# A change to a kernel

A Trainium2 kernel in Tile for eight cores. Each change is traced through the code before it is run; then its result is given, and at the end why.

## The inputs

From the reference program:

~~~python
kernel_name = 'mk_seq_preln_d1_jaxref_r4_01d07f'
~~~

The reference program's inputs, by name, type and shape, before any split over the cores:

~~~text
L0_attn_x: bfloat16 [16, 512, 256]
L0_attn_W_in: bfloat16 [768, 256]
L0_attn_W_out: bfloat16 [256, 384]
L0_attn_A_log: bfloat16 [384, 8]
L0_attn_B: bfloat16 [384, 8]
L0_attn_C: bfloat16 [384, 8]
L0_attn_ln_in_g: bfloat16 [256]
L0_attn_ln_in_b: bfloat16 [256]
L0_attn_ln_out_g: bfloat16 [256]
L0_attn_ln_out_b: bfloat16 [256]
L0_ffn_w1: bfloat16 [8, 1024, 256]
L0_ffn_w2: bfloat16 [8, 256, 512]
L0_ffn_router_w: bfloat16 [8, 256]
~~~

## The kernel

This version passes the check below.

~~~python
from concourse import mybir
import concourse.bass as bass
from concourse.dve_ops import TENSOR_MUL_SAT
from concourse.libnrt import PhysicalAddress
from concourse.replica_groups import get_dma_mask_from_physical, logical_to_physical_core_id
F32 = mybir.dt.float32
BF = mybir.dt.bfloat16
FH = mybir.dt.float16
U16 = mybir.dt.uint16
I32 = mybir.dt.int32
OP = mybir.AluOpType
AF = mybir.ActivationFunctionType
AX = mybir.AxisListType
D = 256
DI = 384
NG = 24
YS = 64.0
EPS = 1e-5
LN001 = -4.605170185988091
LN09 = -0.10536051565782628
TANH5 = 0.9999092042625951
def input_shard_spec():
    return {"L0_attn_x": (("core_a", "core_b", "hbm"), None, None)}
def kernel(tc, ins, outs):
    nc = tc.nc
    v, s, g, t = nc.vector, nc.scalar, nc.gpsimd, nc.tensor
    out = outs[0]
    x_d = ins["L0_attn_x"][:, :, :].flatten_outer_dims()
    with (
        tc.sbuf_pool(name="cst", bufs=1) as cp,
        tc.sbuf_pool(name="wrk", bufs=2) as wp,
        tc.psum_pool(name="ps", bufs=1) as pp,
    ):
        fctx = tc.sbuf_pool(name="front", bufs=1)
        fp = fctx.__enter__()
        keep = ("big", "every", "x2", "xb", "z2", "pos", "pw", "cnt0", "cnt1", "cnt2", "cnt3", "ixs0", "ixs1", "ixs2", "ixs3", "idb", "idh", "fin", "woutT", "gof",
                "rwT", "jr", "jm", "neghalf", "tri", "ones", "sel16", "e256", "rmp")
        def ct(shape, dt, name):
            return (cp if name in keep else fp).tile(shape, dt, name=name, tag=name)
        x = ct([128, 8, D], BF, "x")
        xv = x_d.rearrange("(c j) d -> c j d", j=8)
        nc.sync.dma_start(x[:, 0:4, :], xv[:, 0:4, :])
        nc.sync.dma_start(x[:, 4:8, :], xv[:, 4:8, :])
        winT = ct([128, 2, 768], BF, "winT")
        nc.sync.dma_start_transpose(winT[:], ins["L0_attn_W_in"][:, :])
        woutT = ct([128, 3, D], BF, "woutT")
        nc.sync.dma_start_transpose(woutT[:], ins["L0_attn_W_out"][:, :])
        big = ct([128, 5, 8192], FH, "big")
        w1v = [big[:, q, :].bitcast(BF).rearrange("p (e k f) -> p e k f", e=4, k=2) for q in (0, 2)]
        w2T = big[:, 4, :].bitcast(BF).rearrange("p (e m d) -> p e m d", e=8, m=4)
        for e in range(8):
            nc.sync.dma_start_transpose(w1v[e // 4][:, e % 4, :, :], ins["L0_ffn_w1"][e])
            nc.sync.dma_start_transpose(w2T[:, e, :, :], ins["L0_ffn_w2"][e])
        every = ct([128, 4, 8, 512], BF, "every")
        evf = every[:].rearrange("p q r f -> p (q r f)")
        def yv(q, a, n):
            return big[:, q, a : a + n]
        par = ct([16, 3, NG, 8], BF, "par")
        for i, n in enumerate(("L0_attn_A_log", "L0_attn_B", "L0_attn_C")):
            s.dma_start(par[:, i, :, :], ins[n][:, :].rearrange("(g p) d -> p g d", p=16))
        gb = ct([128, 2, 2], BF, "gb")
        for i, n in enumerate(("L0_attn_ln_in_g", "L0_attn_ln_in_b")):
            s.dma_start(gb[:, i, :], ins[n][:].rearrange("(k p) -> p k", p=128))
        rw = ct([8, D], BF, "rw")
        s.dma_start(rw[:], ins["L0_ffn_router_w"][:, :])
        gob = ct([128, 2, D], BF, "gob")
        for i, n in enumerate(("L0_attn_ln_out_g", "L0_attn_ln_out_b")):
            s.dma_start(gob[:, i, :], ins[n][:].unsqueeze(0).to_broadcast([128, D]))
        ramp = ct([128, 128], F32, "ramp")
        g.iota(ramp[:], [[1, 128]], base=0, channel_multiplier=-1, allow_small_or_imprecise_dtypes=True)
        idh = ct([128, 128], FH, "idh")
        v.tensor_scalar(idh[:], ramp[:], 0.0, None, OP.is_equal)
        idb = ct([128, 128], BF, "idb")
        v.tensor_scalar(idb[:], ramp[:], 0.0, None, OP.is_equal)
        neghalf = ct([128, 8], F32, "neghalf")
        v.memset(neghalf[:], -0.5)
        gbf = ct([128, 2, 2], F32, "gbf")
        v.tensor_copy(gbf[:], gb[:])
        st1 = ct([128, 8, 6], F32, "st1")
        mv1 = ct([128, 8, 2], F32, "mv1")
        vv = ct([128, 8], F32, "vv")
        r1 = ct([128, 8], F32, "r1")
        nm1 = ct([128, 8], F32, "nm1")
        for j in range(8):
            v.bn_stats(st1[:, j, :], x[:, j, :])
            v.bn_aggr(mv1[:, j, :], st1[:, j, :])
            if j % 4 == 3:
                hs = slice(j - 3, j + 1)
                v.tensor_scalar(vv[:, hs], mv1[:, hs, 1], 1.0 + EPS, EPS * EPS, OP.mult, OP.add)
                g.tensor_tensor(r1[:, hs], vv[:, hs], neghalf[:, hs], OP.pow)
                v.scalar_tensor_tensor(nm1[:, hs], mv1[:, hs, 0], -1.0, r1[:, hs], OP.mult, OP.mult)
        xh = yv(3, 6144, 2048).rearrange("p (j d) -> p j d", j=8)
        for j in range(8):
            if j % 2:
                s.activation(xh[:, j, :], x[:, j, :], AF.Identity, scale=r1[:, j : j + 1], bias=nm1[:, j : j + 1])
            else:
                v.tensor_scalar(xh[:, j, :], x[:, j, :], r1[:, j : j + 1], nm1[:, j : j + 1], OP.mult, OP.add)
        xnT = yv(1, 6144, 2048).rearrange("p (k j c) -> p k j c", k=2, j=8)
        for h in range(2):
            for k in range(2):
                pT = pp.tile([128, 4, 128], FH, name="pT", tag="dy"[(h + k) % 2])
                for jj4 in range(4):
                    t.transpose(pT[:, jj4, :], xh[:, 4 * h + jj4, k * 128 : (k + 1) * 128], idh[:])
                o = xnT[:, k, 4 * h : 4 * h + 4, :]
                if h == 0:
                    s.activation(o, pT[:], AF.Identity, scale=gbf[:, 0, k : k + 1], bias=gbf[:, 1, k : k + 1])
                else:
                    v.tensor_scalar(o, pT[:], gbf[:, 0, k : k + 1], gbf[:, 1, k : k + 1], OP.mult, OP.add)
        r3 = ramp[:].rearrange("q (a b) -> q a b", b=16)
        eq = ct([128, 8, 16], F32, "eq")
        v.tensor_scalar(eq[:], r3, 0.0, None, OP.is_equal)
        dlt = ct([128, 16], F32, "dlt")
        v.tensor_reduce(dlt[:], eq[:].rearrange("q a b -> q b a"), AX.X, OP.add)
        jm = ct([128, 8], F32, "jm")
        v.tensor_reduce(jm[:], eq[:], AX.X, OP.add)
        jr = ct([128, 8], F32, "jr")
        g.iota(jr[:], [[1, 8]], base=0, channel_multiplier=0, allow_small_or_imprecise_dtypes=True)
        jj = ct([128, 8], F32, "jj")
        jcol = ct([128, 1], F32, "jcol")
        v.tensor_tensor(jj[:], jm[:], jr[:], OP.mult)
        v.tensor_reduce(jcol[:], jj[:], AX.X, OP.add)
        sg = ct([128, 8], F32, "sg")
        v.memset(sg[:], 1.0)
        v.memset(sg[:, 1::2], -1.0)
        ram2 = ct([128, 15, 16], F32, "ram2")
        g.iota(ram2[:], [[-16, 15], [1, 16]], base=112, channel_multiplier=-1, allow_small_or_imprecise_dtypes=True)
        eqr = ct([128, 15, 16], FH, "eqr")
        v.tensor_scalar(eqr[:], ram2[:], 0.0, None, OP.is_equal)
        sgp = ct([128, 1], F32, "sgp")
        v.tensor_tensor(jj[:], jm[:], sg[:], OP.mult)
        v.tensor_reduce(sgp[:], jj[:], AX.X, OP.add)
        m7 = ct([128, 1], F32, "m7")
        v.tensor_scalar(m7[:], jcol[:], -1.0, 7.0, OP.mult, OP.add)
        jp1 = ct([128, 8], F32, "jp1")
        v.tensor_scalar(jp1[:], jr[:], 1.0, None, OP.add)
        tri = ct([128, 128], BF, "tri")
        v.tensor_scalar(tri[:], ramp[:], 0.0, None, OP.is_gt)
        ones = ct([128, 128], BF, "ones")
        v.memset(ones[:], 1.0)
        sel16 = ct([128, 128], F32, "sel16")
        v.tensor_copy(sel16[:].rearrange("c (a b) -> c a b", b=16), dlt[:].unsqueeze(1).to_broadcast([128, 8, 16]))
        e256 = ct([128, 8], F32, "e256")
        v.tensor_scalar(e256[:], jr[:], 256.0, -1.0, OP.mult, OP.add)
        rmp = ct([128, 256], FH, "rmp")
        g.iota(rmp[:], [[1, 256]], base=0, channel_multiplier=0, allow_small_or_imprecise_dtypes=True)
        sel = ct([16, 128], BF, "sel")
        v.tensor_copy(sel[:].rearrange("p (j q) -> p j q", q=16), idb[0:16, 0:16].unsqueeze(1).to_broadcast([16, 8, 16]))
        pA = pp.tile([128, 512], F32, name="pA", tag="g0")
        pB = pp.tile([128, 512], F32, name="pB", tag="g1")
        pf = par[:].rearrange("p i g d -> p (i g d)")
        t.matmul(pA[:, 0:384], sel[:], pf[:, 0:384], start=True, stop=True)
        t.matmul(pB[:, 0:192], sel[:], pf[:, 384:576], start=True, stop=True)
        lnd = ct([128, NG, 8], F32, "lnd")
        v.tensor_scalar(lnd[:].rearrange("q g d -> q (g d)"), pA[:, 0:192], LN001, 0.0, OP.max, OP.min)
        v.tensor_scalar(lnd[:], lnd[:], LN09, None, OP.add)
        bw = ct([128, NG, 8], F32, "bw")
        wv = ct([128, NG, 8], F32, "wv")
        s.activation(bw[:].rearrange("q g d -> q (g d)"), pA[:, 192:384], AF.Copy, scale=0.1 * YS)
        v.tensor_tensor(wv[:].rearrange("q g d -> q (g d)"), bw[:].rearrange("q g d -> q (g d)"), pB[:, 0:192], OP.mult)
        def dmul(eng, dst, vals, msk):
            return eng.tensor_tensor(
                dst.rearrange("q g (a p) -> q (g a) p", p=16),
                vals[:].rearrange("q g a -> q (g a)").unsqueeze(2).to_broadcast([128, NG * 8, 16]),
                msk[:].unsqueeze(1).to_broadcast([128, NG * 8, 16]),
                OP.mult,
            )
        dltL = ct([128, 16], F32, "dltL")
        v.tensor_scalar(dltL[:], dlt[:], sgp[:], -1.0, OP.mult, OP.mult)
        eL = ct([128, NG, 8], F32, "eL")
        s.activation(eL[:], lnd[:], AF.Exp, scale=m7[:])
        Lm = yv(1, 0, 3072).rearrange("p (g c) -> p g c", g=NG)
        dmul(g, Lm, eL, dltL)
        tmp = ct([128, NG, 8], F32, "tmp")
        lnds = ct([128, NG], F32, "lnds")
        wds = ct([128, NG], F32, "wds")
        jmb = jm[:].unsqueeze(1).to_broadcast([128, NG, 8])
        v.tensor_tensor(tmp[:], lnd[:], jmb, OP.mult)
        v.tensor_reduce(lnds[:], tmp[:], AX.X, OP.add)
        v.tensor_tensor(tmp[:], wv[:], jmb, OP.mult)
        v.tensor_reduce(wds[:], tmp[:], AX.X, OP.add)
        e3 = ct([128, NG, 8], F32, "e3")
        v.tensor_tensor(e3[:], lnds[:].unsqueeze(2).to_broadcast([128, NG, 8]), jp1[:].unsqueeze(1).to_broadcast([128, NG, 8]), OP.mult)
        s.activation(e3[:], e3[:], AF.Exp)
        d8 = ct([128, NG], F32, "d8")
        v.tensor_copy(d8[:], e3[:, :, 7])
        D8 = evf[:, 0:3072].bitcast(FH).rearrange("p (g c) -> p g c", g=NG)
        s.activation(D8, d8[:].unsqueeze(2).to_broadcast([128, NG, 128]), AF.Copy)
        v.memset(D8.rearrange("q g (b c) -> q g b c", b=2)[:, :, :, 0], 0.0)
        v.tensor_tensor(e3[:], e3[:], wds[:].unsqueeze(2).to_broadcast([128, NG, 8]), OP.mult)
        sgn = ct([128, 8], F32, "sgn")
        v.tensor_scalar(sgn[:], sg[:], -1.0, None, OP.mult)
        v.tensor_tensor(e3[:], e3[:], sgn[:].unsqueeze(1).to_broadcast([128, NG, 8]), OP.mult)
        W3 = yv(1, 3072, 3072).rearrange("p (g c) -> p g c", g=NG)
        w3_ins = dmul(g, W3, e3, dlt)
        ek = ct([128, NG, 8], F32, "ek")
        s.activation(ek[:], lnd[:], AF.Exp, scale=jcol[:])
        v.tensor_tensor(ek[:], ek[:], wv[:], OP.mult)
        kv = ct([128, NG], F32, "kv")
        v.tensor_reduce(kv[:], ek[:], AX.X, OP.add)
        kf = ct([128, NG], FH, "kf")
        v.tensor_scalar(kf[:], kv[:], sgp[:], None, OP.mult)
        pk = pp.tile([128, 8, NG], F32, name="pk", tag="u1")
        for a in range(8):
            t.matmul(pk[:, a, :], eqr[:, 7 - a : 15 - a, :].rearrange("q a b -> q (a b)"), kf[:], start=True, stop=True)
        kv2 = ct([128, NG, 8], F32, "kv2")
        v.tensor_copy(kv2[:].rearrange("q g a -> q a g"), pk[:])
        Km = yv(3, 0, 3072).rearrange("p (g c) -> p g c", g=NG)
        dmul(v, Km, kv2, dlt)
        om = ct([128, NG, 8], F32, "om")
        s.activation(om[:], lnd[:], AF.Exp)
        ab = ct([128, NG, 8], F32, "ab")
        s.activation(ab[:], bw[:], AF.Abs)
        aw = ct([128, NG, 8], F32, "aw")
        s.activation(aw[:], wv[:], AF.Abs)
        sc = ct([128, NG], F32, "sc")
        fl = ct([128, NG, 9], BF, "fl")
        bad = ct([1, 1], I32, "bad")
        def check_clips():
            g.tensor_scalar(om[:], om[:], -1.0, 1.0, OP.mult, OP.add)
            v.reciprocal(om[:], om[:])
            g.tensor_tensor(ab[:], ab[:], om[:], OP.mult)
            g.tensor_scalar(fl[:, :, 0:8], ab[:], 10.0 * 0.1 * YS, None, OP.is_gt)
            g.tensor_tensor(aw[:], aw[:], om[:], OP.mult)
            v.tensor_reduce(sc[:], aw[:], AX.X, OP.add)
            g.tensor_scalar(fl[:, :, 8], sc[:], YS, None, OP.is_gt)
            pfl = pp.tile([1, 216], F32, name="pfl", tag="y")
            t.matmul(pfl[:], ones[:, 0:1], fl[:].rearrange("q g d -> q (g d)"), start=True, stop=True)
            cntb = ct([1, 1], F32, "cntb")
            v.tensor_reduce(cntb[:], pfl[:], AX.X, OP.add)
            v.tensor_scalar(bad[:], cntb[:], 1.0, None, OP.min)
        pR = pp.tile([128, 2, 8], BF, name="pR", tag="u0")
        rwT = ct([128, 2, 8], BF, "rwT")
        for k in range(2):
            t.transpose(pR[:, k, :], rw[:, k * 128 : (k + 1) * 128], idb[0:8, 0:8])
        v.tensor_copy(rwT[:], pR[:])
        gof = ct([128, D], F32, "gof")
        v.tensor_copy(gof[:], gob[:, 0, :])
        X = evf[:, 6144:9216].bitcast(FH).rearrange("p (g j c) -> p g j c", g=NG, j=8)
        T = evf[:, 9216:12288].bitcast(FH).rearrange("p (g j c) -> p g j c", g=NG, j=8)
        xT = yv(3, 3072, 3072).rearrange("p (g c) -> p g c", g=NG)
        Z = ct([128, 8, NG, 16], FH, "Z")
        def inproj(blk):
            gs = slice(8 * blk, 8 * blk + 8)
            for off in (0, 384):
                for hj in range(2):
                    ps = pp.tile([128, 4, 128], F32, name="ps", tag="%s%d" % ("gu"[off // 384], hj))
                    for i in range(4):
                        for k in range(2):
                            t.matmul(
                                ps[:, i, :], xnT[:, k, 4 * hj + i, :],
                                winT[:, k, off + 128 * blk : off + 128 * blk + 128], start=(k == 0), stop=(k == 1),
                            )
                    i_ = ps[:].rearrange("c j (g p) -> c g j p", p=16)
                    if off == 0:
                        v.tensor_scalar(X[:, gs, 4 * hj : 4 * hj + 4, :], i_, 5.0, -5.0, OP.min, OP.max)
                    else:
                        s.activation(T[:, gs, 4 * hj : 4 * hj + 4, :], i_, AF.Tanh)
            Tf = T[:, gs].rearrange("c g j p -> c (g j p)")
            v.tensor_scalar(Tf, Tf, TANH5, -TANH5, OP.min, OP.max)
            pT2 = pp.tile([128, 8, 128], FH, name="pT2", tag="d")
            for gg in range(8):
                t.transpose(pT2[:, gg, :], X[:, 8 * blk + gg, :, :].rearrange("c j p -> c (j p)"), idh[:])
            s.activation(xT[:, gs, :], pT2[:], AF.Copy)
        def ssm(q):
            pu = pp.tile([128, 512], F32, name="pu", tag="a%d" % (q % 2))
            for gg in range(4):
                gi = q * 4 + gg
                t.matmul(pu[:, gg * 128 : gg * 128 + 128], Lm[:, gi, :], xT[:, gi, :], start=True, stop=True)
            S = wp.tile([128, 513], FH, name="S", tag="S")
            v.tensor_tensor_scan(
                S[:, 1:513], D8[:, q * 4 : q * 4 + 4, :].rearrange("q g c -> q (g c)"), pu[:], 0.0, OP.mult, OP.add,
            )
            v.memset(S[:, 0:512].rearrange("q (a c) -> q a c", c=64)[:, :, 0], 0.0)
            py = pp.tile([128, 512], F32, name="py", tag=("y", "u1")[q % 2])
            for gg in range(4):
                gi = q * 4 + gg
                t.matmul(py[:, gg * 128 : gg * 128 + 128], xT[:, gi, :], Km[:, gi, :], start=True, stop=False)
                t.matmul(py[:, gg * 128 : gg * 128 + 128], S[:, gg * 128 : gg * 128 + 128], W3[:, gi, :], start=False, stop=True)
            v.tensor_tensor(
                Z[:, :, q * 4 : q * 4 + 4, :].rearrange("c j g p -> c g j p"),
                py[:].rearrange("c (g j p) -> c g j p", g=4, j=8), T[:, q * 4 : q * 4 + 4, :, :], OP.mult,
            )
        def stepwise():
            xs = yv(1, 0, 6144).rearrange("p (j g b c) -> p j g b c", j=8, g=6, b=2)[0:16]
            dec = ct([16, NG, 8], F32, "dec")
            s.activation(dec[:], lnd[0:16], AF.Exp)
            v.tensor_scalar(dec[:], dec[:], -1.0, None, OP.mult)
            b01 = ct([16, NG, 8], F32, "b01")
            v.tensor_scalar(b01[:], par[:, 1], 0.1, None, OP.mult)
            cf = ct([16, NG, 8], F32, "cf")
            v.tensor_copy(cf[:], par[:, 2])
            hst = ct([16, 6, 2, 8], F32, "hst")
            inc = ct([16, 6, 2, 8], F32, "inc")
            yst = ct([16, 6, 2], F32, "yst")
            for gq in range(4):
                gs = slice(6 * gq, 6 * gq + 6)
                for j in range(8):
                    nc.sync.dma_start(out=xs[:, j].rearrange("p g b c -> p g (b c)"), in_=xT[16 * j : 16 * j + 16, gs, :])
                v.memset(hst[:], 0.0)
                def over_b(w):
                    return w[:, gs, :].unsqueeze(2).to_broadcast([16, 6, 2, 8])
                with tc.For_i(0, 64, 1) as i:
                    for j in range(8):
                        xj = xs[:, j, :, :, bass.ds(i, 1)]
                        v.tensor_tensor(inc[:], xj.to_broadcast([16, 6, 2, 8]), over_b(b01), OP.mult)
                        v.tensor_tensor(hst[:], hst[:], over_b(dec), OP.mult)
                        v.tensor_tensor(hst[:], hst[:], inc[:], OP.add)
                        v.tensor_scalar(hst[:], hst[:], 5.0, -5.0, OP.min, OP.max)
                        v.tensor_tensor(inc[:], hst[:], over_b(cf), OP.mult)
                        v.tensor_reduce(yst[:], inc[:], AX.X, OP.add)
                        v.tensor_scalar(yst[:], yst[:], 5.0, -5.0, OP.min, OP.max)
                        v.tensor_scalar(xj, yst[:].unsqueeze(3), YS, None, OP.mult)
                for j in range(8):
                    nc.sync.dma_start(out=xT[16 * j : 16 * j + 16, gs, :], in_=xs[:, j].rearrange("p g b c -> p g (b c)"))
            for q in range(6):
                pyt = pp.tile([128, 4, 128], FH, name="pyt", tag="y")
                for gg in range(4):
                    t.transpose(pyt[:, gg, :], xT[:, 4 * q + gg, :], idh[:])
                v.tensor_tensor(
                    Z[:, :, q * 4 : q * 4 + 4, :].rearrange("c j g p -> c g j p"),
                    pyt[:].rearrange("c g (j p) -> c g j p", p=16), T[:, q * 4 : q * 4 + 4, :, :], OP.mult,
                )
        for blk in range(3):
            inproj(blk)
            ssm(2 * blk)
            ssm(2 * blk + 1)
        with tc.issue_after(w3_ins.ins if hasattr(w3_ins, "ins") else w3_ins):
            check_clips()
        flag = nc.values_load(
            bad[0:1, 0:1], min_val=0, max_val=1, skip_runtime_bounds_check_because="a count clamped to 1",
        )
        with tc.If(flag > 0):
            stepwise()
        xb = ct([128, 8, D], F32, "xb")
        with tc.issue_after(w3_ins.ins if hasattr(w3_ins, "ins") else w3_ins):
            g.tensor_tensor(xb[:], x[:], gob[:, 1, :].unsqueeze(1).to_broadcast([128, 8, D]), OP.add)
            for a, b in ((12288, 16384), (3072, 6144)):
                g.memset(evf[:, a:b], 0.0)
        x2 = xb
        z2 = ct([128, 8, D], FH, "z2")
        pos = ct([128, 8, 8], F32, "pos")
        pw = ct([128, 8, 2], F32, "pw")
        cnt = [ct([1, 16], I32, "cnt%d" % h) for h in range(2)]
        ixs = [ct([128, 33], U16, "ixs%d" % h) for h in range(4)]
        for h in range(4):
            v.memset(ixs[h][:, 32:33], 0)
        def wt(shape, dt, name):
            return wp.tile(shape, dt, name=name, tag=name)
        def bc(ap, shape):
            return ap.to_broadcast(shape)
        def attn_out(h):
            js = [2 * h, 2 * h + 1]
            oc = wt([128, 2, D], F32, "oc")
            po = pp.tile([128, 2, D], F32, name="po", tag="gu"[h % 2] + "0")
            for i, j in enumerate(js):
                pz = pp.tile([128, 3, 128], FH, name="pz", tag="a%d" % (j % 2))
                for k in range(3):
                    t.transpose(pz[:, k, :], Z[:, j, 8 * k : 8 * k + 8, :].rearrange("c g p -> c (g p)"), idh[:])
                zT = wt([128, 3, 128], FH, "zT")
                s.activation(zT[:], pz[:], AF.Copy)
                for k in range(3):
                    t.matmul(po[:, i, :], zT[:, k, :], woutT[:, k, :], start=(k == 0), stop=(k == 2))
            v.tensor_scalar(oc[:], po[:], 5.0 * YS, -5.0 * YS, OP.min, OP.max)
            st = wt([128, 2, 6], F32, "st")
            mv = wt([128, 2, 2], F32, "mv")
            for i in range(2):
                v.bn_stats(st[:, i, :], oc[:, i, :])
                v.bn_aggr(mv[:, i, :], st[:, i, :])
            va = wt([128, 2], F32, "va")
            v.tensor_scalar(va[:], mv[:, :, 1], EPS * YS * YS, None, OP.add)
            ro = wt([128, 2], F32, "ro")
            g.tensor_tensor(ro[:], va[:], neghalf[:, 0:2], OP.pow)
            st2 = wt([128, 2, 6], F32, "st2")
            mv2 = wt([128, 2, 2], F32, "mv2")
            nm = wt([128, 2], F32, "nm")
            v.scalar_tensor_tensor(nm[:], mv[:, :, 0], -1.0, ro[:], OP.mult, OP.mult)
            for i in range(2):
                s.activation(oc[:, i, :], oc[:, i, :], AF.Identity, scale=ro[:, i : i + 1], bias=nm[:, i : i + 1])
            g.tensor_tensor(oc[:], oc[:], gof[:].unsqueeze(1).to_broadcast([128, 2, D]), OP.mult)
            x2h = x2[:, 2 * h : 2 * h + 2, :]
            v.tensor_tensor(x2h, oc[:], x2h, OP.add)
            for i, j in enumerate(js):
                v.bn_stats(st2[:, i, :], x2[:, j, :])
                v.bn_aggr(mv2[:, i, :], st2[:, i, :])
            va2 = wt([128, 2], F32, "va2")
            v.tensor_scalar(va2[:], mv2[:, :, 1], EPS, None, OP.add)
            r2 = wt([128, 2], F32, "r2")
            g.tensor_tensor(r2[:], va2[:], neghalf[:, 0:2], OP.pow)
            nm2 = wt([128, 2], F32, "nm2")
            v.scalar_tensor_tensor(nm2[:], mv2[:, :, 0], -1.0, r2[:], OP.mult, OP.mult)
            pz2 = pp.tile([128, 2, 2, 128], FH, name="pz2", tag="dy"[h % 2])
            for i, j in enumerate(js):
                s.activation(z2[:, j, :], x2[:, j, :], AF.Identity, scale=r2[:, i : i + 1], bias=nm2[:, i : i + 1])
                for k in range(2):
                    t.transpose(pz2[:, i, k, :], z2[:, j, k * 128 : k * 128 + 128], idh[:])
            z2T = wt([128, 2, 2, 128], FH, "z2T")
            s.activation(z2T[:], pz2[:], AF.Copy)
            if h % 2 == 0:
                pl_[0] = pp.tile([128, 144], F32, name="rt", tag="gu"[(h // 2) % 2] + "1")
                pl_[1] = pl_[0][:, 0:32].rearrange("c (j e) -> c j e", e=8)
            for i in range(2):
                for k in range(2):
                    t.matmul(pl_[1][:, 2 * (h % 2) + i, :], z2T[:, i, k, :], rwT[:, k, :], start=(k == 0), stop=(k == 1))
        pl_ = [None, None]
        def router(q):
            lg = wt([128, 4, 8], F32, "lg")
            v.tensor_copy(lg[:], pl_[1])
            mx = wt([128, 4, 8], F32, "mx")
            mi = wt([128, 4, 8], U16, "mi")
            for i in range(4):
                v.max(mx[:, i, :], lg[:, i, :])
                v.max_index(mi[:, i, :], mx[:, i, :], lg[:, i, :])
            mk = wt([128, 2, 4, 8], F32, "mk")
            mif = wt([128, 2, 4], F32, "mif")
            v.tensor_copy(mif[:], mi[:, :, 0:2].rearrange("c j k -> c k j"))
            v.tensor_tensor(
                mk[:].rearrange("c k j e -> c (k j) e"), jr[:].unsqueeze(1).to_broadcast([128, 8, 8]),
                mif[:].rearrange("c k j -> c (k j)").unsqueeze(2).to_broadcast([128, 8, 8]), OP.is_equal,
            )
            msk = wt([128, 4, 8], BF, "msk")
            v.tensor_tensor(msk[:], mk[:, 0], mk[:, 1], OP.add)
            m4 = msk[:].rearrange("c (h i) e -> c h i e", i=2)
            pp1 = pl_[0][:, 32:80]
            rk = pp1[:, 0:32].rearrange("c (h i e) -> c h i e", h=2, i=2)
            for i in range(2):
                t.matmul(pp1[:, 32:48].rearrange("c (h e) -> c h e", h=2), ones[:], m4[:, :, i, :], start=(i == 0), stop=(i == 1))
            t.matmul(rk[:, :, 0, :], tri[:], m4[:, :, 0, :], start=True, stop=True)
            t.matmul(rk[:, :, 1, :], ones[:], m4[:, :, 0, :], start=True, stop=False)
            t.matmul(rk[:, :, 1, :], tri[:], m4[:, :, 1, :], start=False, stop=True)
            v.tensor_scalar(cnt[q][:], pp1[0:1, 32:48], 1.0, None, OP.max)
            pr = wt([128, 4, 8], F32, "pr")
            p4 = pos[:, 4 * q : 4 * q + 4, :]
            ph = p4.rearrange("c j e -> c (j e)")
            v.scalar_tensor_tensor(pr[:].rearrange("c j e -> c (j e)"), pp1[:, 0:32], 1.0, msk[:].rearrange("c j e -> c (j e)"), OP.add, OP.mult)
            v.tensor_scalar(ph, pr[:].rearrange("c j e -> c (j e)"), -1.0, None, OP.add)
            v.tensor_tensor(pr[:], pr[:], e256[:].unsqueeze(1).to_broadcast([128, 4, 8]), OP.add)
            ix = wt([128, 2, 4], F32, "ix")
            v.tensor_tensor(mk[:], mk[:], pr[:].unsqueeze(1).to_broadcast([128, 2, 4, 8]), OP.mult)
            v.tensor_reduce(ix[:].rearrange("c k j -> c (k j)"), mk[:].rearrange("c k j e -> c (k j) e"), AX.X, OP.add)
            ixm = wt([128, 8, 8], F32, "ixm")
            v.tensor_tensor(
                ixm[:], ix[:].rearrange("c k j -> c (k j)").unsqueeze(2).to_broadcast([128, 8, 8]),
                jm[:].unsqueeze(1).to_broadcast([128, 8, 8]), OP.mult,
            )
            pi = pl_[0][:, 80:144].rearrange("c (k h m) -> c k h m", k=2, h=2)
            t.matmul(pl_[0][:, 80:144], sel16[:], ixm[:].rearrange("c a m -> c (a m)"), start=True, stop=True)
            for hh in range(2):
                v.tensor_copy(ixs[2 * q + hh][:, 0:32].rearrange("c (k m) -> c k m", k=2), pi[:, :, hh, :])
            dl = wt([128, 4, 8], F32, "dl")
            v.tensor_tensor(dl[:], mx[:], bc(mx[:, :, 0:1], [128, 4, 8]), OP.subtract)
            th = wt([128, 4, 8], F32, "th")
            s.activation(th[:], dl[:], AF.Tanh, scale=0.5)
            den = wt([128, 4, 8], F32, "den")
            v.tensor_scalar(den[:], th[:], -1.0, 1.0, OP.mult, OP.add)
            v.reciprocal(den[:], den[:])
            ex = wt([128, 4, 8], F32, "ex")
            v.tensor_scalar(ex[:], th[:], 1.0, None, OP.add)
            v.tensor_tensor(ex[:], ex[:], den[:], OP.mult)
            sm = wt([128, 4], F32, "sm")
            v.tensor_reduce(sm[:], ex[:], AX.X, OP.add)
            v.reciprocal(sm[:], sm[:])
            v.tensor_tensor(pw[:, 4 * q : 4 * q + 4, :], ex[:, :, 0:2], sm[:].unsqueeze(2).to_broadcast([128, 4, 2]), OP.mult)
        fin = cp.tile([128, 8, D], BF, name="fin")
        ET = mybir.EngineType
        why = "counts of 256 tokens, at least 1"
        sh = {}
        engs = ((t, ET.PE), (v, ET.DVE), (s, ET.Activation))
        nv = {}
        def counts(h):
            for eng, et in engs:
                _, nv[et, h] = nc.values_load_multi_w_load_instructions(
                    cnt[h // 2][0:1, 8 * (h % 2) : 8 * (h % 2) + 8], engines=[et], min_val=1, max_val=256,
                    skip_runtime_bounds_check_because=why,
                )
        def shapes(h, e):
            for eng, et in engs:
                one = (1, nv[et, h][e])
                if eng is t:
                    shp = [[one]]
                elif eng is v:
                    shp = [[one], [one, (256, 2)], [one, (264, 2)]]
                else:
                    shp = [[one, (256, 2)], [one, (264, 2)], [(2, nv[et, h][e]), (1, 2)]]
                sh[et, h, e] = [eng.shape_register(3 * e + q) for q in range(len(shp))]
                eng.move_shape(sh[et, h, e], shp)
        def Yq(h):
            return big[:, 1 + 2 * (h % 2), 0:4096]
        ohs, zds, a1s = {}, {}, {}
        def onehot(h, e):
            if e == 0:
                counts(h)
            shapes(h, e)
            oh = wp.tile([128, 2, 256], BF, name="oh", tag="oh%d" % (e % 2))
            r = sh[ET.DVE, h, e][0]
            for i in range(2):
                v.tensor_scalar(
                    oh[:, i, :].shape_from_register(r), rmp[:].shape_from_register(r),
                    pos[:, 2 * h + i, e : e + 1], None, OP.is_equal,
                )
            ohs[h, e] = oh
        def disp(h, e):
            pd = pp.tile([128, 2, 256], F32, name="pd", tag="d")
            r = sh[ET.PE, h, e][0]
            oh = ohs[h, e]
            for k in range(2):
                for i in range(2):
                    t.matmul(
                        pd[:, k, :].shape_from_register(r), z2[:, 2 * h + i, k * 128 : k * 128 + 128],
                        oh[:, i, :].shape_from_register(r), start=(i == 0), stop=(i == 1),
                    )
            zd = wp.tile([128, 2, 256], BF, name="zd", tag="zd")
            r = sh[ET.Activation, h, e][0]
            s.activation(zd[:].shape_from_register(r), pd[:].shape_from_register(r), AF.Copy)
            zds[h, e] = zd
        def w1(h, e):
            zd = zds[h, e]
            r = sh[ET.PE, h, e][0]
            ra = sh[ET.Activation, h, e]
            rd = sh[ET.DVE, h, e]
            for mm in range(2):
                pg = pp.tile([128, 2, 256], F32, name="pg", tag="g%d" % mm)
                pu = pp.tile([128, 2, 256], F32, name="pu", tag="u%d" % mm)
                for p_, off in ((pg, 0), (pu, 512)):
                    for m2 in range(2):
                        o = off + (2 * mm + m2) * 128
                        for k in range(2):
                            t.matmul(
                                p_[:, m2, :].shape_from_register(r), w1v[e // 4][:, e % 4, k, o : o + 128],
                                zd[:, k, :].shape_from_register(r), start=(k == 0), stop=(k == 1),
                            )
                si = wp.tile([128, 2, 264], FH, name="si", tag="si")
                s.activation(si[:, :, 0:256].shape_from_register(ra[1]), pg[:].shape_from_register(ra[0]), AF.Silu)
                a1 = wp.tile([128, 2, 256], BF, name="a1", tag="a1%d" % mm)
                v.custom_op(
                    TENSOR_MUL_SAT, out=a1[:].shape_from_register(rd[1]), in0=pu[:].shape_from_register(rd[1]),
                    in1=si[:, :, 0:256].shape_from_register(rd[2]), s0=3.0e38, s1=-3.0e38,
                )
                a1s[h, e, mm] = a1
        def w2(h, e):
            py = pp.tile([128, 2, 256], F32, name="py", tag="y")
            r = sh[ET.PE, h, e][0]
            for hh in range(2):
                for m in range(4):
                    t.matmul(
                        py[:, hh, :].shape_from_register(r), w2T[:, e, m, hh * 128 : hh * 128 + 128],
                        a1s[h, e, m // 2][:, m % 2, :].shape_from_register(r), start=(m == 0), stop=(m == 3),
                    )
            r = sh[ET.Activation, h, e]
            Y = Yq(h).rearrange("p (e n q) -> p e q n", e=8, q=2)
            s.activation(Y[:, e].shape_from_register(r[2]), py[:].shape_from_register(r[0]), AF.Copy)
        Gs = {}
        def gather(h):
            Gs[h] = wt([128, 516], F32, "G")
            g.indirect_copy(Gs[h][:], Yq(h).bitcast(F32), ixs[h][:], i_know_this_is_slow=True)
        def combine(h):
            Gh = Gs[h][:].bitcast(FH).rearrange("p (n q) -> p n q", q=2)
            for i in range(2):
                j = 2 * h + i
                pc = pp.tile([128, 2, 2, 128], F32, name="pc", tag="a%d" % i)
                for k in range(2):
                    for hh in range(2):
                        o = k * 256 + i * 128
                        t.matmul(pc[:, k, hh, :], Gh[:, o : o + 128, hh], idh[:], start=True, stop=True)
                f1 = wt([128, D], F32, "f1")
                v.scalar_tensor_tensor(f1[:], pc[:, 0].rearrange("c a b -> c (a b)"), pw[:, j, 0:1], x2[:, j, :], OP.mult, OP.add)
                v.scalar_tensor_tensor(fin[:, j, :], pc[:, 1].rearrange("c a b -> c (a b)"), pw[:, j, 1:2], f1[:], OP.mult, OP.add)
        def moe():
            seq = [(h, e) for h in range(4) for e in range(8)]
            onehot(*seq[0])
            disp(*seq[0])
            onehot(*seq[1])
            for i, (h, e) in enumerate(seq):
                if i + 1 < 32:
                    disp(*seq[i + 1])
                if i + 2 < 32:
                    onehot(*seq[i + 2])
                w1(h, e)
                if i:
                    w2(*seq[i - 1])
                if h and e == 0:
                    gather(h - 1)
                if h and e == 5:
                    combine(h - 1)
                    send(h - 1)
            w2(3, 7)
            gather(3)
            combine(3)
            send(3)
        def send(h):
            mine = fin[:, 2 * h : 2 * h + 2, :].rearrange("c j d -> c (j d)")
            if h == 0:
                cc.wait_entry_barrier(synchronizes=[fin[:]])
            for arm in tc.SwitchCoreId([ET.Pool], n=128):
                rank = arm.logical % 8
                root = arm.logical - rank
                me, dst = [logical_to_physical_core_id(q) for q in (arm.logical, root)]
                pa = PhysicalAddress.from_phys(dst)
                if rank:
                    cc.remote_dma(
                        every[:, h, rank, :], mine, remote_sem=cc.sems[h], pid=pa.pnc, routing_id=pa.rid,
                        dma_engine_mask=get_dma_mask_from_physical(me, dst),
                    )
                else:
                    n = sum(get_dma_mask_from_physical(logical_to_physical_core_id(root + q), dst).bit_count() for q in range(1, 8))
                    cc.wait_inc(cc.sems[h], n, acquire=[every[:, h, 1:8, :]])
            ov = out[:, :, :].flatten_outer_dims().rearrange("(r c j) d -> c r j d", r=8, j=8)[:, :, 2 * h : 2 * h + 2, :]
            nc.sync.dma_start(out=ov[:, 0], in_=mine.rearrange("c (j d) -> c j d", j=2))
            nc.sync.dma_start(out=ov[:, 1:8], in_=every[:, h, 1:8, :].rearrange("c r (j d) -> c r j d", j=2))
        with tc.collective(replica_groups=[list(range(8))], shared_outs=[every[:]], sems=4) as cc:
            for q in range(2):
                attn_out(2 * q)
                attn_out(2 * q + 1)
                router(q)
            with tc.manual_schedule(engines={ET.PE, ET.Activation, ET.DVE}):
                moe()
        fctx.__exit__(None, None, None)
~~~

## The check

Each version is built for the chip and then run in the instruction-level simulator with its race detector on. The run must end, and the outputs must be finite and agree with the reference within bounds. A version can fail by a data race, a semaphore race, a deadlock, NaN or inf, wrong values, a read of memory that it has not written, or a refusal by the build. The simulator fills memory that was never written with NaN and refuses most reads of bytes that still belong to an earlier tile. Tile gives a tile its slot at its first write; tiles of one tag take their slots in the order in which the code first writes them, while other ready work may be reordered; a deadlock over slots is found when the kernel is built.

## Change 1, to the kernel above

~~~diff
--- before.py
+++ after.py
@@ -29,6 +29,7 @@
     with (
         tc.sbuf_pool(name="cst", bufs=1) as cp,
         tc.sbuf_pool(name="wrk", bufs=2) as wp,
+        tc.sbuf_pool(name="wr1", bufs=1) as w1p,
         tc.psum_pool(name="ps", bufs=1) as pp,
     ):
         fctx = tc.sbuf_pool(name="front", bufs=1)
@@ -208,6 +209,8 @@
         dmul(v, Km, kv2, dlt)
         om = ct([128, NG, 8], F32, "om")
         s.activation(om[:], lnd[:], AF.Exp)
+        warm = ct([128, 1], F32, "warm")
+        s.activation(warm[:], om[:, 0, 0:1], AF.Silu)
         ab = ct([128, NG, 8], F32, "ab")
         s.activation(ab[:], bw[:], AF.Abs)
         aw = ct([128, NG, 8], F32, "aw")
@@ -348,10 +351,12 @@
             return wp.tile(shape, dt, name=name, tag=name)
         def bc(ap, shape):
             return ap.to_broadcast(shape)
+        def w4(shape, dt, name, h):
+            return w1p.tile(shape, dt, name=name, tag="%s%d" % (name, h))
         def attn_out(h):
             js = [2 * h, 2 * h + 1]
-            oc = wt([128, 2, D], F32, "oc")
-            po = pp.tile([128, 2, D], F32, name="po", tag="gu"[h % 2] + "0")
+            oc = w4([128, 2, D], F32, "oc", h)
+            po = pp.tile([128, 2, D], F32, name="po", tag="gu"[h % 2] + "01"[h // 2])
             for i, j in enumerate(js):
                 pz = pp.tile([128, 3, 128], FH, name="pz", tag="a%d" % (j % 2))
                 for k in range(3):
@@ -361,18 +366,18 @@
                 for k in range(3):
                     t.matmul(po[:, i, :], zT[:, k, :], woutT[:, k, :], start=(k == 0), stop=(k == 2))
             v.tensor_scalar(oc[:], po[:], 5.0 * YS, -5.0 * YS, OP.min, OP.max)
-            st = wt([128, 2, 6], F32, "st")
-            mv = wt([128, 2, 2], F32, "mv")
+            st = w4([128, 2, 6], F32, "st", h)
+            mv = w4([128, 2, 2], F32, "mv", h)
             for i in range(2):
                 v.bn_stats(st[:, i, :], oc[:, i, :])
                 v.bn_aggr(mv[:, i, :], st[:, i, :])
-            va = wt([128, 2], F32, "va")
+            va = w4([128, 2], F32, "va", h)
             v.tensor_scalar(va[:], mv[:, :, 1], EPS * YS * YS, None, OP.add)
-            ro = wt([128, 2], F32, "ro")
+            ro = w4([128, 2], F32, "ro", h)
             g.tensor_tensor(ro[:], va[:], neghalf[:, 0:2], OP.pow)
-            st2 = wt([128, 2, 6], F32, "st2")
-            mv2 = wt([128, 2, 2], F32, "mv2")
-            nm = wt([128, 2], F32, "nm")
+            st2 = w4([128, 2, 6], F32, "st2", h)
+            mv2 = w4([128, 2, 2], F32, "mv2", h)
+            nm = w4([128, 2], F32, "nm", h)
             v.scalar_tensor_tensor(nm[:], mv[:, :, 0], -1.0, ro[:], OP.mult, OP.mult)
             for i in range(2):
                 s.activation(oc[:, i, :], oc[:, i, :], AF.Identity, scale=ro[:, i : i + 1], bias=nm[:, i : i + 1])
@@ -382,21 +387,21 @@
             for i, j in enumerate(js):
                 v.bn_stats(st2[:, i, :], x2[:, j, :])
                 v.bn_aggr(mv2[:, i, :], st2[:, i, :])
-            va2 = wt([128, 2], F32, "va2")
+            va2 = w4([128, 2], F32, "va2", h)
             v.tensor_scalar(va2[:], mv2[:, :, 1], EPS, None, OP.add)
-            r2 = wt([128, 2], F32, "r2")
+            r2 = w4([128, 2], F32, "r2", h)
             g.tensor_tensor(r2[:], va2[:], neghalf[:, 0:2], OP.pow)
-            nm2 = wt([128, 2], F32, "nm2")
+            nm2 = w4([128, 2], F32, "nm2", h)
             v.scalar_tensor_tensor(nm2[:], mv2[:, :, 0], -1.0, r2[:], OP.mult, OP.mult)
             pz2 = pp.tile([128, 2, 2, 128], FH, name="pz2", tag="dy"[h % 2])
             for i, j in enumerate(js):
                 s.activation(z2[:, j, :], x2[:, j, :], AF.Identity, scale=r2[:, i : i + 1], bias=nm2[:, i : i + 1])
                 for k in range(2):
                     t.transpose(pz2[:, i, k, :], z2[:, j, k * 128 : k * 128 + 128], idh[:])
-            z2T = wt([128, 2, 2, 128], FH, "z2T")
+            z2T = w4([128, 2, 2, 128], FH, "z2T", h)
             s.activation(z2T[:], pz2[:], AF.Copy)
             if h % 2 == 0:
-                pl_[0] = pp.tile([128, 144], F32, name="rt", tag="gu"[(h // 2) % 2] + "1")
+                pl_[0] = pp.tile([128, 144], F32, name="rt", tag="a%d" % (h // 2))
                 pl_[1] = pl_[0][:, 0:32].rearrange("c (j e) -> c j e", e=8)
             for i in range(2):
                 for k in range(2):
~~~

### Trace

1. The diff in order.
 - Hunk 1: a new SBUF pool `wr1`, `bufs=1`, named `w1p`, opened between `wrk` and `ps`.
 - Hunk 2: a tile `warm` [128,1] F32 in the `front` pool, written by a ScalarE Silu from `om[:, 0, 0:1]`.
 - Hunk 3: helper `w4` with one tag per `h`; `oc` uses it. `po` goes from tags g0/u0/g0/u0 to g0/u0/g1/u1 for h = 0..3.
 - Hunk 4: `st`, `mv`, `va`, `ro`, `st2`, `mv2`, `nm` move to `w4`.
 - Hunk 5: `va2`, `r2`, `nm2`, `z2T` move to `w4`. `rt` goes from tag g1 (router 0) and u1 (router 1) to a0 and a1.

2. Hunk 2, `warm`. The source `om` is written one line earlier by `s.activation(om[:], lnd[:], AF.Exp)`, all 128 partitions, under that name. The only later writer is `g.tensor_tensor`-style work in `check_clips`, starting with `g.tensor_scalar(om[:], om[:], ...)`, a write after a read on another engine that Tile orders. Nothing reads `warm`. The value is finite: `lnd` is at most ln 0.9 after the clamp, so `om` lies between 0 and 1 and Silu of it is finite. SBUF to SBUF on ScalarE with F32 is legal. The neighbour `ab` uses Abs; the Trainium skill (ScalarE: Activation LUTs) says a load is normally put before each activation whose set is not active, so only time is at stake. This line is harmless.

3. Hunks 1 and 3 to 5, space. Is there room? Bytes per partition, padded to 32.
 - `cst`: big 81920, every 32768, xb 8192, z2 4096, fin 4096, woutT 1536, gof 1024, small ones (idb, idh, tri, ones 1024; sel16 512; rmp 512; pos 256; pw 64; ixs 384; cnt 128; rwT, jr, jm, neghalf, e256 160) 3040. Sum 136672.
 - `wrk` per copy: S 1056, zT 768, router tiles 1632, oh0 and oh1 2048, zd 1024, si 1056, a10 and a11 2048, G 2080, f1 1024. Sum 12736, twice 25472.
 - `wr1`: 4 × (oc 2048 + z2T 1024 + st and st2 128 + eight small tiles of 32, 256) = 4 × 3456 = 13824.
 - `front`: x 4096, winT 3072, par 1152, Z 6144, the 768-byte tiles lnd, bw, wv, eL, tmp, e3, ek, kv2, om, ab, aw 8448, stepwise tiles 3136, ramp, eq, rw 1536, gob 1024, ram2 960, eqr 480, fl 448, sel 256, st1 192, the rest about 1216. Sum about 32160, `warm` included.
 Total about 208128 against about 208 KiB, the usable size the Trainium skill (SBUF) gives. About 4.7 KB remain. It is tight, but the sum fits.

4. `w4` names. `oc` for h = 0..3 has tags oc0..oc3, each allocated once, so no slot is ever reused in `wr1`. All have their writer before their readers: `oc` by `v.tensor_scalar(oc[:], po[:], ...)`, `st` by `bn_stats`, `ro` by the Pool pow, `z2T` by `s.activation(z2T[:], pz2[:], AF.Copy)`. The helper takes `h` from `attn_out`'s argument. Closed.

5. PSUM tags of `po`. The pool has `bufs=1`, with eight tags g0, g1, u0, u1, a0, a1, d, y: eight banks, and no new tag is made by the change. `po` is [128,2,256] F32 = 2048 bytes, one bank. At h = 2 it takes g1, last used in `inproj(2)` by `ps`, released by the X clamp. At h = 3 it takes u1, last used by `py` of `ssm(5)` (`("y", "u1")[q % 2]`), released by the Z multiply. Both earlier users finish without needing `po`. Afterwards `w1` takes g1 and u1, which `po` releases at the `oc` clamp. No circle arises here.

6. PSUM tag of `rt`. New line: `pl_[0] = pp.tile([128, 144], F32, name="rt", tag="a%d" % (h // 2))`. The unchanged `pz` line is `pz = pp.tile([128, 3, 128], FH, name="pz", tag="a%d" % (j % 2))`. So a0 now serves both `rt` of router 0 and every even-j `pz`. Does one of those need the slot while `rt` still holds it? The first writes of tag a0 in code order:
 - attn_out(0), j = 0: `pz` by `t.transpose`; released after `s.activation(zT[:], pz[:], AF.Copy)`.
 - attn_out(0), end: `rt` by `t.matmul(pl_[1][:, 0 + i, :], z2T..., rwT...)`, since h % 2 == 0 creates it and `2 * (h % 2) + i` is 0 and 1.
 - attn_out(1), j = 2: `pz`, tag "a0" because 2 % 2 = 0.
 With one slot, the third tile may be written only once `rt` is released.

7. When is `rt` released? Its accessors include the logits matmuls of h = 0 (columns 0 to 15), the logits matmuls of h = 1 (`2 * (h % 2) + i` = 2, 3, columns 16 to 31, same `pl_[1]` because h = 1 makes no new tile), then router(0): `v.tensor_copy(lg[:], pl_[1])`, the count and rank matmuls in columns 32 to 79, and the final copies from `pi` in columns 80 to 143. The release depends on all of them.

8. Does an accessor need the waiting `pz`? Backwards from the h = 1 logits matmul: it reads `z2T` (h = 1), copied from `pz2`, transposed from `z2[:, 2, :]`, made from `x2[:, 2, :]` after `v.tensor_tensor(x2h, oc[:], x2h, OP.add)`, where `oc` (h = 1) is the clamp of `po`, whose matmuls use `zT` of j = 2, copied from `pz` of j = 2. That `pz` waits for the slot a0. So `pz`(j=2) waits for release of `rt`, release waits for the h = 1 logits matmul, and that matmul waits for `pz`(j=2). The circle is closed.

9. Can reordering open it? `pz`(j=2) could only escape by being first written before `rt`, but tiles of one tag get first writes in code order, and `rt` comes first. Different tags for other tiles do not help, nor does the fresh `oc1`. `manual_schedule` starts only at `moe()`, so it plays no part. In the version before, `rt` had g1 and u1 while `po` had g0 and u0 and `pz` a0 and a1, so no tile of `attn_out(1)` shared `rt`'s slot.

10. The second trip, h = 2 and 3: `rt` takes a1, and `pz` of j = 7 (7 % 2 = 1) in attn_out(3) waits for it, while router(1) needs h = 3's logits. The same circle stands there, though the build meets the first one earlier.

11. Weighing. Space is tight but fits by the sum; `warm`, `w4` and `po` close. The circle over the only slot of a0 depends on no timing and involves no runtime value. The forecast is a deadlock over slots, found while the kernel is scheduled at build, at `pz` of j = 2 in attn_out(1).

Verdict before the run: it deadlocks (chance of passing: 2 in 100).

### Result

The version deadlocked.

~~~text
concourse.bass_interp.DeadlockException: Deadlock detected!
Tile pz_1232 (needed by I-1233, InstMatmult from kernel.py::363) is waiting for a slot of tag 'a1' of pool 'ps' (bufs=1); all of that tag's slots are held by pz_1120.
Tile pz_1111 (needed by I-1112, InstMatmult from kernel.py::363) is waiting for a slot of tag 'a0' of pool 'ps' (bufs=1); all of that tag's slots are held by rt_1104.
If the tiles on a line above must be live at the same time, raise bufs= for their tag or give some of them another tag.
Core 0, ins I-1113, InstMatmult from kernel.py::363 deadlocked waiting for instruction I-1112, InstMatmult from kernel.py::363 to start in instruction I-1113
Core 0, ins I-1114, InstMatmult from kernel.py::363 deadlocked waiting for instruction I-1112, InstMatmult from kernel.py::363 to start in instruction I-1114
Core 0, ins I-1116, InstActivation from kernel.py::365 deadlocked waiting for instruction I-1113, InstMatmult from kernel.py::363 to complete in instruction I-1116
Core 0, ins I-1116, InstActivation from kernel.py::365 deadlocked waiting for instruction I-1112, InstMatmult from kernel.py::363 to complete in instruction I-1116
Core 0, ins I-1117, InstMatmult from kernel.py::367 deadlocked waiting for instruction I-1116, InstActivation from kernel.py::365 to complete in instruction I-1117
Core 0, ins I-1118, InstMatmult from kernel.py::367 deadlocked waiting for instruction I-1116, InstActivation from kernel.py::365 to complete in instruction I-1118
Core 0, ins I-1118, InstMatmult from kernel.py::367 deadlocked waiting for instruction I-1117, InstMatmult from kernel.py::367 to start in instruction I-1118
Core 0, ins I-1119, InstMatmult from kernel.py::367 deadlocked waiting for instruction I-1116, Ins
~~~

## Trying a fix

Step 8 found this circle: pz_1111, needed by I-1112, waits for a0 under rt_1104. The new rt tag set it off. One repair is to take tags that pz, po and pz2 of attn_out(1) and attn_out(3) leave alone; g0 and u0 also clear step 10's a1 case.

~~~diff
--- before.py
+++ after.py
@@ -402,5 +402,5 @@
             s.activation(z2T[:], pz2[:], AF.Copy)
             if h % 2 == 0:
-                pl_[0] = pp.tile([128, 144], F32, name="rt", tag="a%d" % (h // 2))
+                pl_[0] = pp.tile([128, 144], F32, name="rt", tag="gu"[h // 2] + "0")
                 pl_[1] = pl_[0][:, 0:32].rearrange("c (j e) -> c j e", e=8)
             for i in range(2):
~~~

The first rt follows po of h = 0 in g0, the second follows po of h = 1 in u0; both po tiles end at their clamp. Meanwhile attn_out(1) needs u0, a0, a1, y and attn_out(3) needs u1, a0, a1, y, so neither needs rt's bank. The next users are pg and pu in w1, after the routers. The SBUF total is about 4.7 KB below the limit by step 3; a pass is likely. Chance of passing: 85 in 100.

The patched version passed the check.

The pass confirms that this one-line change of tags removes the circle and that the rest of change 1, its SBUF use included, passes; it was not run on a chip. It cures the fault. It gives up the banks `a0` and `a1` for `rt`, and `pu` in the first `w1` now waits for `router(1)` to leave `u0`. Putting the old tags of both `po` and `rt` back would also serve. "leave alone" is too wide: `po` of `attn_out(1)` takes `u0`, before the second `rt`.

## Why change 1 failed

The deciding rule comes from the code and the statement of the check: `bufs=1` gives one slot per tag, and tiles of one tag are first written in code order. A tile that stays live over two calls of `attn_out` may therefore not hold a slot that the second call needs before it can reach its own accesses to that tile. Before change 1 `rt` had `g1` and `u1`, which no other tile of `attn_out` used.

On a chip. The build stops while the instructions are being ordered, so no program exists and nothing reaches a chip.

The trace in hindsight. The forecast was right. Steps 6 to 8 decided it.

Step 2 is false where it names Pool work as "The only later writer" of `om`: `v.reciprocal(om[:], om[:])` on Vector writes it too. Step 6 is false in "The first writes of tag a0 in code order": `pu` of `ssm(0)`, `ssm(2)` and `ssm(4)` comes before. Neither touches the circle.

The sum of step 3 recounts to 208128 bytes, about 4,700 below about 212,800, and the pass of the patched version agrees that the tiles fit. The second circle of step 10, on `a1` at `j` = 7, follows from the code but was not run alone. The message's line on `a1` is likely backlog instead: the `zT` copy of `j` = 3 comes behind that of `j` = 2, and the waiting `pz` is likely that of `j` = 5. The patched version lacks both circles, since no `rt` takes `a0` or `a1`.

To carry over. When a PSUM tile moves to another tag of a pool with `bufs=1`, list every first write of that tag in code order. For a tile whose use spans several calls, check that none of its later accessors needs a tile queued behind it on the same slot.
